# A change to a kernel

A Trainium2 kernel in Tile. Each change is traced through the code before it is run; then its result is given, and at the end why.

## The kernel

This version passes the check below.

~~~python
from contextlib import ExitStack
import numpy as np
import concourse.bass as bass
import concourse.tile as tile
from concourse import mybir
from concourse.masks import make_identity
from concourse._compat import with_exitstack
F32 = mybir.dt.float32
BF16 = mybir.dt.bfloat16
I32 = mybir.dt.int32
AF = mybir.ActivationFunctionType
ALU = mybir.AluOpType
AX = mybir.AxisListType
P = 128
BLK = 16
QW = 512
EPS = 1e-5
EXPO = 0x7F800000
LEAD = 2
NE, NM, NX = 2, 3, 2
PITCH_FF = 50000.0
PITCH_FF_LAST = 29000.0
PITCH_QK = 36000.0
PITCH_W = 20000.0
MARGIN = 600.0
CALLS = (1, 0, 0, 2)
class Pace:
    def __init__(self):
        self.now = 0.0
        self.free = {"v": 0.0, "s": 0.0, "g": 0.0}
    def on(self, engine, ns, ready=0.0):
        t = max(self.free[engine], self.now, ready) + ns
        self.free[engine] = t
        return t
    def v(self, n, ready=0.0):
        return self.on("v", n / 0.96 + 66.0, ready)
    def s(self, n, ready=0.0):
        return self.on("s", n / 1.2 + 90.0, ready)
    def g(self, n, ready=0.0):
        return self.on("g", 2.11 * n + 145.0, ready)
class Side:
    def __init__(self, pace):
        self.pace = pace
        self.streams = []
    def add(self, gen, first=False):
        self.streams.insert(0 if first else len(self.streams), [gen, 0.0, first])
    def step(self, e):
        got = next(e[0], True)
        self.streams.remove(e)
        if got is not True:
            e[1] = got + MARGIN if got else 0.0
            self.streams.insert(0 if e[2] else len(self.streams), e)
    def call(self, n):
        for e in list(self.streams):
            if e[1] <= self.pace.now and (e[2] or n > 0):
                n -= not e[2]
                self.step(e)
    def drain(self, until=lambda: False):
        while self.streams and not until():
            e = min(self.streams, key=lambda e: e[1])
            self.pace.now = max(self.pace.now, e[1]) + 100.0
            self.step(e)
class Banks:
    def __init__(self, pace, make, n):
        self.pace, self.make = pace, make
        self.free = [0.0] * n
        self.k = 0
    def want(self):
        while self.free[self.k % len(self.free)] > self.pace.now:
            yield min(self.free[self.k % len(self.free)], self.pace.now + 2000.0)
    def take(self):
        k = self.k % len(self.free)
        self.k += 1
        self.free[k] = float("inf")
        def done(t):
            self.free[k] = t + MARGIN
        return self.make(), done
@with_exitstack
def tile_attn_fp4ffn_postln(
    ctx: ExitStack,
    tc: tile.TileContext,
    x: bass.AP,
    xT: bass.AP,
    sinT: bass.AP,
    cosT: bass.AP,
    w_qk: bass.AP,
    w_v: bass.AP,
    b_qk: bass.AP,
    b_v: bass.AP,
    w_proj: bass.AP,
    b_proj: bass.AP,
    w_gate: bass.AP,
    w_up: bass.AP,
    w_down: bass.AP,
    out: bass.AP,
):
    nc = tc.nc
    B, N, C = x.shape
    DH, NR = sinT.shape
    FF = w_gate.shape[0]
    HD = DH // 2
    H = C // DH
    NG = 2
    HG = H // NG
    NT = N // P
    NQ = N // QW
    TQ = QW // P
    CC = C // P
    PRE = N - NR
    RB = PRE // QW
    FC = -(-FF // P)
    FH = FF // 2
    WR = 88
    NWR = FF // WR
    SCALE = 1.0 / float(np.sqrt(DH))
    KR = 6 * DH
    KS = KR + 3
    DV = DH + 1
    NQP, NKP, NKL = 3, 3, 9
    assert DH == BLK and HG * DH == P and NQ == 4 and FF % WR == 0 and FH <= QW
    PS = bass.MemoryType.PSUM
    pace = Pace()
    side = Side(pace)
    const = ctx.enter_context(tc.tile_pool(name="const", bufs=1))
    dram = ctx.enter_context(tc.tile_pool(name="dram", bufs=2, space=bass.MemoryType.DRAM))
    ps_e = ctx.enter_context(tc.tile_pool(name="ps_e", bufs=NE, space=PS))
    ps_m = ctx.enter_context(tc.tile_pool(name="ps_m", bufs=NM, space=PS))
    ps_o = ctx.enter_context(tc.tile_pool(name="ps_o", bufs=1, space=PS))
    ps_x = ctx.enter_context(tc.tile_pool(name="ps_x", bufs=NX, space=PS))
    banks = Banks(pace, lambda: ps_x.tile([P, QW], F32, tag="bank", name="bank"), NX)
    def mm(out, lhsT, rhs, start, stop):
        nc.tensor.matmul(out, lhsT=lhsT, rhs=rhs, start=start, stop=stop)
        n = int(np.prod(rhs.shape[1:]))
        pace.now += n / 2.4 + 2.5 if rhs.dtype == BF16 else n / 0.6 + 10.0
    def flip(out, in_, idn):
        nc.tensor.transpose(out, in_, idn)
        pace.now += 60.0 if in_.dtype == BF16 else 110.0
    wp = const.tile([P, CC, C], F32, name="wp")
    bp = const.tile([P, C], F32, name="bp")
    wgu = const.tile([P, 2, CC, FF], F32, name="wgu")
    wd = const.tile([P, FC, C], F32, name="wd")
    ident = const.tile([P, P], F32, name="ident")
    identb = const.tile([P, P], BF16, name="identb")
    nhalf = const.tile([P, 1], F32, name="nhalf")
    bvc = const.tile([P, CC], F32, name="bvc")
    qps = [const.tile([KS, N], BF16, name=f"qp{i}") for i in range(NQP)]
    kps = [const.tile([KS, N], BF16, name=f"kp{i}") for i in range(NKP)]
    vps = [const.tile([P, NT, H, DV], F32, name=f"vp{i}") for i in range(2)]
    po = ps_o.tile([P, QW], F32, name="po")
    wk = ctx.enter_context(tc.tile_pool(name="wk", bufs=2))
    pp = ctx.enter_context(tc.tile_pool(name="pp", bufs=8))
    op = ctx.enter_context(tc.tile_pool(name="op", bufs=2))
    rp = ctx.enter_context(tc.tile_pool(name="rp", bufs=2))
    fw = ctx.enter_context(tc.tile_pool(name="fw", bufs=2))
    early = ExitStack()
    ec = early.enter_context(tc.tile_pool(name="ec", bufs=1))
    ew = early.enter_context(tc.tile_pool(name="ew", bufs=2))
    T0 = RB * QW
    wqk = ec.tile([P, CC, 2, NG, P], F32, name="wqk")
    bqk = ec.tile([P, 2, NG], F32, name="bqk")
    wv = ec.tile([P, CC, C], F32, name="wv")
    cos_sb = ec.tile([P, N - T0], F32, name="cos_sb")
    sin_sb = ec.tile([P, N - T0], F32, name="sin_sb")
    def load_xT(b, blk):
        t = ew.tile([P, CC, QW], F32, tag="xt", name="xt")
        nc.sync.dma_start(
            out=t, in_=xT[b, :, blk * QW : (blk + 1) * QW].rearrange("(c p) n -> p c n", p=P)
        )
        return t
    first_xT = load_xT(0, 0)
    nc.scalar.dma_start(out=wqk, in_=w_qk.rearrange("(c p) s g m -> p c s g m", p=P))
    nc.scalar.dma_start(out=bqk, in_=b_qk)
    if PRE > T0:
        nc.gpsimd.memset(cos_sb[:, : PRE - T0], 1.0)
        nc.gpsimd.memset(sin_sb[:, : PRE - T0], 0.0)
    for src, dst in ((cosT, cos_sb), (sinT, sin_sb)):
        for half in range(2):
            nc.scalar.dma_start(
                out=dst[half * P // 2 : (half + 1) * P // 2, PRE - T0 :],
                in_=src[half * HD : (half + 1) * HD, :]
                .rearrange("(u d) n -> u d n", u=1)
                .broadcast_to([HG, HD, NR]),
            )
    nc.vector.tensor_scalar(sin_sb[: P // 2], sin_sb[: P // 2], -1.0, None, ALU.mult)
    nc.scalar.dma_start(out=wv, in_=w_v.rearrange("(c p) f -> p c f", p=P))
    nc.scalar.dma_start(out=wp, in_=w_proj.rearrange("(c p) f -> p c f", p=P))
    nc.scalar.dma_start(out=bp, in_=b_proj.partition_broadcast(P))
    nc.scalar.dma_start(out=bvc, in_=b_v.rearrange("(c p) -> p c", p=P))
    make_identity(nc, ident)
    nc.gpsimd.tensor_copy(identb, ident)
    nc.gpsimd.memset(nhalf, -0.5)
    for t in kps:
        nc.gpsimd.memset(t[KR:KS, :], 1.0)
    for t in vps:
        nc.gpsimd.memset(t[:, :, :, DH], 1.0)
    nc.vector.memset(po, 0.0)
    def quantize(src, y, rows, nb, eng=None):
        n = nb * BLK
        tt = nc.vector if eng else nc.gpsimd
        cost = pace.v if eng else pace.g
        def blocks(t):
            return t.rearrange("p (n k) -> p n k", k=BLK)
        def wide(t):
            return t[:rows].rearrange("p (n u) -> p n u", u=1).broadcast_to([rows, nb, BLK])
        sc = fw.tile([P, FF // BLK], F32, tag="sc", name="sc")[:, :nb]
        inv = fw.tile([P, FF // BLK], F32, tag="inv", name="inv")[:, :nb]
        m = fw.tile([P, FF], F32, tag="qm", name="qm")[:rows, :n]
        nc.vector.tensor_reduce(sc[:rows], blocks(src), AX.X, ALU.max, apply_absolute_value=True)
        pace.v(n)
        yield
        nc.vector.tensor_scalar(sc[:rows], sc[:rows], 1.0 / 6.0, 1e-12, ALU.mult, ALU.max)
        nc.vector.reciprocal(inv[:rows], sc[:rows])
        nc.vector.tensor_scalar(inv[:rows], inv[:rows], 1.0 - 2.0**-22, None, ALU.mult)
        t = pace.v(3 * 100)
        tt.tensor_tensor(blocks(y), blocks(src), wide(inv), ALU.mult)
        yield cost(n, t)
        nc.vector.tensor_scalar(m.bitcast(I32), y.bitcast(I32), EXPO, None, ALU.bitwise_and)
        nc.vector.tensor_scalar(m, m, 1.0, 1.5 * 2.0**22, ALU.max, ALU.mult)
        t = pace.v(n)
        tt.tensor_tensor(y, y, m, ALU.add)
        cost(n, t)
        if eng:
            yield
        tt.tensor_tensor(y, y, m, ALU.subtract)
        cost(n)
        tt.tensor_tensor(blocks(y), blocks(y), wide(sc), ALU.mult)
        yield cost(n)
    def prepare_weights():
        for m, w in enumerate((w_gate, w_up)):
            for r in range(NWR):
                start = pace.now
                nat = fw.tile([P, C], F32, tag="xr", name="wn")
                nc.sync.dma_start(out=nat[:WR], in_=w[r * WR : (r + 1) * WR, :])
                nq = fw.tile([P, FF], F32, tag="qy", name="wq")[:, :C]
                yield pace.now + 3000.0
                yield from quantize(nat[:WR], nq[:WR], WR, C // BLK)
                yield from banks.want()
                pt, done = banks.take()
                for c in range(CC):
                    flip(pt[:, c * WR : (c + 1) * WR], nq[:WR, c * P : (c + 1) * P], ident[:WR, :WR])
                nc.scalar.copy(
                    wgu[:, m, :, r * WR : (r + 1) * WR],
                    pt[:, : CC * WR].rearrange("p (c r) -> p c r", c=CC),
                )
                done(pace.s(CC * WR))
                yield start + PITCH_W
        for c in range(CC):
            nat = fw.tile([P, FF], F32, tag="h", name="wdn")
            nc.sync.dma_start(out=nat, in_=w_down[c * P : (c + 1) * P, :])
            nq = fw.tile([P, FF], F32, tag="qy", name="wdq")
            yield pace.now + 3000.0
            yield from quantize(nat, nq, P, FF // BLK)
            for f in range(FC):
                k = min(P, FF - f * P)
                yield from banks.want()
                pt, done = banks.take()
                flip(pt[:k, :P], nq[:, f * P : f * P + k], ident)
                nc.scalar.copy(wd[:k, f, c * P : (c + 1) * P], pt[:k, :P])
                done(pace.s(P))
                yield
        yield from banks.want()
        pt, done = banks.take()
        bvw = fw.tile([P, CC, P], F32, tag="c", name="bvw")
        nc.vector.tensor_copy(
            bvw, bvc.rearrange("p (c u) -> p c u", u=1).broadcast_to([P, CC, P])
        )
        for c in range(CC):
            mm(pt[:, :C], bvw[:, c, :], wp[:, c, :], c == 0, c == CC - 1)
        nc.vector.tensor_tensor(bp, pt[:, :C], bp, ALU.add)
        done(pace.v(C))
    scratch = {}
    ready = set()
    def project_qk(b, blk, g, s, xt, fast):
        tt = nc.vector if fast else nc.gpsimd
        cost = pace.v if fast else pace.g
        yield from banks.want()
        pt, done = banks.take()
        for c in range(CC):
            mm(pt, wqk[:, c, s, g, :], xt[:, c, :], c == 0, c == CC - 1)
            if c == 0:
                yield
        q = ew.tile([P, QW], F32, tag="q", name="q")
        nc.scalar.activation(q, pt, AF.Identity, bias=bqk[:, s, g : g + 1])
        t = pace.s(QW)
        done(t)
        if blk >= RB:
            cols = slice(blk * QW - T0, (blk + 1) * QW - T0)
            rot = ew.tile([P, QW], F32, tag="rot", name="rot")
            hp = P // 2
            nc.sync.dma_start(out=rot[:hp], in_=q[hp:])
            nc.sync.dma_start(out=rot[hp:], in_=q[:hp])
            yield t + 3000.0
            tt.tensor_tensor(rot, rot, sin_sb[:, cols], ALU.mult)
            cost(QW)
            tt.tensor_tensor(q, q, cos_sb[:, cols], ALU.mult)
            cost(QW)
            tt.tensor_tensor(q, q, rot, ALU.add)
            t = cost(QW)
        yield t
        part = [ew.tile([P, QW], BF16, tag=f"part{i}", name=f"part{i}") for i in range(3)]
        nc.scalar.copy(part[0], q)
        yield pace.s(QW)
        tt.tensor_tensor(q, q, part[0], ALU.subtract)
        yield cost(QW)
        nc.vector.tensor_copy(part[1], q)
        t = pace.v(QW // 2)
        tt.tensor_tensor(part[2], q, part[1], ALU.subtract)
        yield cost(QW, t)
        for i in range(3):
            for half in range(2):
                nc.sync.dma_start(
                    out=scratch[b, s][
                        i, g * HG : (g + 1) * HG, half * HD : (half + 1) * HD, blk * QW : (blk + 1) * QW
                    ],
                    in_=part[i][half * P // 2 : (half + 1) * P // 2],
                )
    def project_v(b, t, xt):
        yield from banks.want()
        pt, done = banks.take()
        for c in range(CC):
            mm(pt[:, :C], xt[:, c, t % TQ * P : (t % TQ + 1) * P], wv[:, c, :], c == 0, c == CC - 1)
        nc.scalar.copy(
            vps[b % 2][:, t, :, 0:DH], pt[:, :C].rearrange("p (h d) -> p h d", h=H)
        )
        done(pace.s(C))
        yield
    def start_batch(b):
        for s in range(2):
            scratch[b, s] = dram.tile([3, H, DH, N], BF16, tag=f"sc{s}", name=f"scratch{s}")
    def prepare(b, groups, fast=False):
        start = pace.now
        n = 0
        for g in groups:
            for blk in range(NQ):
                xt = first_xT if (b, g, blk) == (0, 0, 0) else load_xT(b, blk)
                if not fast:
                    yield start + n * PITCH_QK
                    yield pace.now + 4000.0
                for s in range(2):
                    if not fast:
                        yield start + n * PITCH_QK
                    n += 1
                    yield from project_qk(b, blk, g, s, xt, fast)
                    if g == 0 and not fast:
                        for t in range(2):
                            yield from project_v(b, blk * TQ + 2 * s + t, xt)
            ready.add((b, g))
    def prepare_v(b):
        for blk in range(NQ):
            xt = load_xT(b, blk)
            yield pace.now + 4000.0
            for t in range(TQ):
                yield from project_v(b, blk * TQ + t, xt)
    items = []
    for b in range(B):
        if b < B - 1 or B == 1:
            items += [(b, tuple((h, c) for c in range(NQ))) for h in range(H)]
        else:
            items += [
                (b, tuple((h0 + j, c) for j in range(NQ)))
                for c in range(NQ)
                for h0 in range(0, H, NQ)
            ]
    kfree = list(kps)
    rows = {}
    def load_item(i):
        b, chunks = items[i]
        qp = qps[i % NQP]
        ks = {}
        def fetch(t, s, h, cols, dst):
            sc = scratch[b, s]
            w = dst.stop - dst.start
            if s == 0:
                parts = [(0, 3, 0), (3, 2, 1), (5, 1, 2)]
            for r, k, p in parts if s == 0 else [(0, 3, None), (3, 2, None), (5, 1, None)]:
                src = sc[0:k, h, :, cols] if p is None else sc[p : p + 1, h, :, cols]
                if p is not None and k > 1:
                    src = src.broadcast_to([k, DH, w])
                nc.sync.dma_start(out=t[r * DH : (r + k) * DH, dst], in_=src)
        if chunks[0][0] == chunks[1][0]:
            fetch(qp, 0, chunks[0][0], slice(0, N), slice(0, N))
        else:
            for j, (h, c) in enumerate(chunks):
                cols = slice(c * QW, (c + 1) * QW)
                fetch(qp, 0, h, cols, slice(j * QW, (j + 1) * QW))
        for h, c in chunks:
            if h not in ks:
                ks[h] = kfree.pop(0)
                fetch(ks[h], 1, h, slice(0, N), slice(0, N))
        rows[i] = qp, [ks[h] for h, c in chunks]
    def release_item(i):
        qp, ks = rows.pop(i)
        for t in ks:
            if not any(t is u for u in kfree):
                kfree.append(t)
    def shift(qp, mx):
        neg = wk.tile([P, NT], F32, tag="neg", name="neg")
        sp = wk.tile([P, 3, NT], BF16, tag="sp", name="sp")
        nc.vector.tensor_reduce(neg, mx, AX.X, ALU.max, negate=True)
        nc.vector.tensor_copy(sp[:, 0, :], neg)
        nc.vector.tensor_tensor(neg, neg, sp[:, 0, :], ALU.subtract)
        nc.vector.tensor_copy(sp[:, 1, :], neg)
        nc.vector.tensor_tensor(sp[:, 2, :], neg, sp[:, 1, :], ALU.subtract)
        yield pace.v(300)
        yield from banks.want()
        pt, done = banks.take()
        pb = pt.bitcast(BF16)[: 3 * NT, :P]
        flip(pb, sp.rearrange("p r t -> p (r t)"), identb)
        st = wk.tile([3 * NT, P], BF16, tag="st", name="st")
        nc.scalar.copy(st, pb)
        done(pace.s(P))
        nc.sync.dma_start(out=qp[KR:KS, :].rearrange("r (t p) -> r t p", p=P), in_=st)
    def maxima():
        for i in range(len(items)):
            qp, ks = rows[i]
            mx = wk.tile([P, NT, NQ], F32, tag="mx", name="mx")
            for t in range(NT):
                for kc in range(NQ):
                    pm = ps_m.tile([P, QW], F32, tag="pm", name="pm")
                    mm(
                        pm,
                        qp[:KR, t * P : (t + 1) * P],
                        ks[t // TQ][:KR, kc * QW : (kc + 1) * QW],
                        True,
                        True,
                    )
                    nc.vector.tensor_reduce(mx[:, t, kc : kc + 1], pm, AX.X, ALU.max)
                    pace.v(QW)
                    if t == NT - 1 and kc == NQ - 1:
                        side.add(shift(qp, mx), first=True)
                    yield
    o_sb = {}
    def normalize(y, dst, key):
        st = fw.tile([P, nc.vector.BN_STATS_DIM], F32, tag=f"st{key}", name="st")
        mv = fw.tile([P, nc.vector.BN_AGGR_DIM], F32, tag=f"mv{key}", name="mv")
        rs = fw.tile([P, 1], F32, tag=f"rs{key}", name="rs")
        nc.vector.bn_stats(st, y)
        nc.vector.bn_aggr(mv, st)
        t = pace.v(C + 80)
        nc.gpsimd.tensor_scalar(rs, mv[:, 1:2], EPS, None, ALU.add)
        nc.gpsimd.tensor_tensor(rs, rs, nhalf, ALU.pow)
        pace.g(0, t)
        yield pace.g(0)
        nc.vector.tensor_scalar(dst, y, mv[:, 0:1], rs, ALU.subtract, ALU.mult)
        pace.v(C)
    def feed_forward(b, t, fast=None):
        o = o_sb[b]
        xr = fw.tile([P, C], F32, tag="xr", name="xr")
        nc.sync.dma_start(out=xr, in_=x[b, t * P : (t + 1) * P, :])
        yield from banks.want()
        pt, done = banks.take()
        for c in range(CC):
            flip(pt[:, c * P : (c + 1) * P], o[:, t, c * P : (c + 1) * P], ident)
        oT = fw.tile([P, CC, P], F32, tag="c", name="oT")
        nc.scalar.copy(oT.rearrange("p c f -> p (c f)"), pt[:, : CC * P])
        done(pace.s(C))
        yield pace.now + 2500.0
        nc.gpsimd.tensor_tensor(xr, xr, bp, ALU.add)
        yield pace.g(C)
        yield from banks.want()
        pt, done = banks.take()
        for c in range(CC):
            mm(pt[:, :C], oT[:, c, :], wp[:, c, :], c == 0, c == CC - 1)
        x2 = fw.tile([P, C], F32, tag="x2", name="x2")
        nc.vector.tensor_tensor(x2, pt[:, :C], xr, ALU.add)
        done(pace.v(C))
        yield
        yield from normalize(x2, x2, "a")
        yield
        dq = fw.tile([P, FF], F32, tag="qy", name="dq")[:, :C]
        yield from quantize(x2, dq, P, C // BLK, fast)
        yield from banks.want()
        pt, done = banks.take()
        for c in range(CC):
            flip(pt[:, c * P : (c + 1) * P], dq[:, c * P : (c + 1) * P], ident)
        xqT = fw.tile([P, CC, P], F32, tag="c", name="xqT")
        nc.scalar.copy(xqT.rearrange("p c f -> p (c f)"), pt[:, : CC * P])
        tx = pace.s(C)
        done(tx)
        yield tx
        h = fw.tile([P, FF], F32, tag="h", name="h")
        for half in range(2):
            cols = slice(half * FH, (half + 1) * FH)
            yield from banks.want()
            pg, done = banks.take()
            for c in range(CC):
                mm(pg[:, :FH], xqT[:, c, :], wgu[:, 0, c, cols], c == 0, c == CC - 1)
                if c == 0:
                    yield
            th = fw.tile([P, FH], F32, tag="th", name="th")
            nc.scalar.activation(th, pg[:, :FH], AF.Tanh, scale=0.5)
            yield pace.s(FH)
            nc.vector.scalar_tensor_tensor(th, th, 1.0, pg[:, :FH], ALU.add, ALU.mult)
            done(pace.v(FH))
            yield
            yield from banks.want()
            pu, done = banks.take()
            for c in range(CC):
                mm(pu[:, :FH], xqT[:, c, :], wgu[:, 1, c, cols], c == 0, c == CC - 1)
                if c == 0:
                    yield
            nc.vector.scalar_tensor_tensor(h[:, cols], pu[:, :FH], 0.5, th, ALU.mult, ALU.mult)
            th_done = pace.v(FH)
            done(th_done)
            yield
        hq = fw.tile([P, FF], F32, tag="qy", name="hq")
        yield from quantize(h, hq, P, FF // BLK, fast)
        hqT = fw.tile([P, FC, P], F32, tag="hqT", name="hqT")
        for f0 in range(0, FC, TQ):
            yield from banks.want()
            pt, done = banks.take()
            full = 0
            for f in range(f0, min(f0 + TQ, FC)):
                k = min(P, FF - f * P)
                cols = slice((f - f0) * P, (f - f0 + 1) * P)
                flip(pt[:k, cols], hq[:, f * P : f * P + k], ident)
                full += k == P
            nc.scalar.copy(
                hqT[:, f0 : f0 + full, :].rearrange("p f t -> p (f t)"), pt[:, : full * P]
            )
            tx = pace.s(full * P)
            if k < P:
                nc.scalar.copy(hqT[:k, f, :], pt[:k, cols])
                tx = pace.s(P)
            done(tx)
            yield
        yield tx
        yield from banks.want()
        pt, done = banks.take()
        for f in range(FC):
            k = min(P, FF - f * P)
            mm(pt[:, :C], hqT[:k, f, :], wd[:k, f, :], f == 0, f == FC - 1)
            if f == FC // 2 - 1:
                yield
        y = fw.tile([P, C], F32, tag="c", name="y")
        nc.vector.tensor_tensor(y, pt[:, :C], x2, ALU.add)
        done(pace.v(C))
        yield
        yield from normalize(y, y, "b")
        nc.sync.dma_start(out=out[b, t * P : (t + 1) * P, :], in_=y)
    ffq = []
    def feed_forwards():
        while True:
            while not ffq:
                yield pace.now + 500.0
            at, b, t = ffq.pop(0)
            if at is None:
                return
            yield at
            yield from feed_forward(b, t)
    def weigh(i, kt, prs):
        b, chunks = items[i]
        for j, (h, c) in enumerate(chunks):
            nc.tensor.matmul(
                po[32 * j : 32 * j + DV, :],
                lhsT=vps[b % 2][:, kt, h, :],
                rhs=prs[j],
                start=(kt == 0),
                stop=(kt == NT - 1),
            )
        pace.now += 1000.0
        if kt == NT - 1:
            raw = rp.tile([P, QW], F32, tag="raw", name="raw")
            nc.scalar.copy(raw, po)
            side.add(divide(i, raw, pace.s(QW)), first=True)
    def divide(i, raw, t):
        b, chunks = items[i]
        if b not in o_sb:
            o_sb[b] = op.tile([P, NT, C], F32, tag="o", name="o_sb")
        o = o_sb[b]
        yield t
        yield from banks.want()
        pt, done = banks.take()
        for t in range(TQ):
            flip(pt[:, t * P : (t + 1) * P], raw[:, t * P : (t + 1) * P], ident)
        yield
        h, c = chunks[0]
        rs = rp.tile([P, TQ, NQ, 1], F32, tag="rs", name="rs")
        if chunks[1][0] == h:
            order = "p (t j d) -> p j t d"
            dst = o[:, :, h * DH : (h + 1) * DH].rearrange("p (j t) d -> p j t d", j=NQ)
        else:
            order = "p (t j d) -> p t j d"
            dst = o[:, c * TQ : (c + 1) * TQ, h * DH : (h + NQ) * DH].rearrange(
                "p t (j d) -> p t j d", j=NQ
            )
        got = pt.rearrange(order, t=TQ, j=NQ)
        nc.vector.reciprocal(rs, got[:, :, :, DH : DH + 1])
        nc.vector.tensor_tensor(
            dst, got[:, :, :, 0:DH], rs.broadcast_to([P, TQ, NQ, DH]), ALU.mult
        )
        done(pace.v(400))
        if i == len(items) - 1:
            return
        pitch = PITCH_FF if b + 2 < B else PITCH_FF_LAST
        due = max(pace.now, ffq[-1][0] + pitch if ffq else 0.0)
        if b == B - 1 and B > 1:
            tiles = range(c * TQ, (c + 1) * TQ) if h == H - NQ else ()
        else:
            tiles = range(NT) if h == H - 1 else ()
        for k, u in enumerate(tiles):
            ffq.append((due + k * pitch, b, u))
    def chain(gens):
        for gen in gens:
            yield from gen
    def run(*gens):
        live = [[gen, 0.0] for gen in gens]
        while live:
            e = min(live, key=lambda e: e[1])
            pace.now = max(pace.now, e[1])
            got = next(e[0], True)
            if got is True:
                live.remove(e)
            else:
                e[1] = got + MARGIN if got else pace.now
    mxs = maxima()
    def need(i):
        if i >= len(items):
            return
        b, chunks = items[i]
        g = max(h for h, c in chunks) // HG
        if (b, g) not in ready:
            print("draining for", i)
            side.drain(lambda: (b, g) in ready)
        if b == B - 1 and B > 1 and len(kfree) < NQ:
            for gg in range(NG):
                if (b, gg) not in ready:
                    print("draining for", i, gg)
                    side.drain(lambda: (b, gg) in ready)
            early.close()
            late = ctx.enter_context(tc.tile_pool(name="late", bufs=1))
            for k in range(NKL):
                t = late.tile([KS, N], BF16, name=f"kl{k}")
                nc.gpsimd.memset(t[KR:KS, :], 1.0)
                kfree.append(t)
        load_item(i)
    start_batch(0)
    run(prepare(0, [0], True))
    need(0)
    side.add(prepare_v(0))
    for k in range(NT * NQ):
        next(mxs)
        pace.now += 400.0
        side.call(1)
    need(1)
    for _ in range(LEAD * NQ):
        next(mxs, None)
        pace.now += 400.0
        side.call(1)
    side.add(feed_forwards())
    side.add(feed_forwards())
    pending = None
    for i in range(len(items)):
        b, chunks = items[i]
        qp, ks = rows[i]
        if i % H == 0:
            gens = [prepare(0, [1])] if b == 0 else []
            if b + 1 < B:
                start_batch(b + 1)
                gens.append(prepare(b + 1, range(NG)))
            side.add(chain(gens))
            if b == 0:
                side.add(prepare_weights())
        for kt in range(NT):
            if kt == 1:
                need(i + 2)
            prs = []
            for j in range(NQ):
                sc = ps_e.tile([P, QW], F32, tag="sc", name="sc")
                mm(sc, ks[j][:, kt * P : (kt + 1) * P], qp[:, j * QW : (j + 1) * QW], True, True)
                pr = pp.tile([P, QW], F32, tag="pr", name="pr")
                nc.scalar.activation(pr, sc, AF.Exp, scale=SCALE)
                pace.s(QW)
                prs.append(pr)
                next(mxs, None)
                if j == 1 and pending is not None:
                    weigh(*pending)
                side.call(CALLS[j])
            pending = (i, kt, prs)
        release_item(i)
    weigh(*pending)
    ffq.append((None, 0, 0))
    ffq.append((None, 0, 0))
    side.drain()
    last = range(NT) if B == 1 else range(NT - TQ, NT)
    run(*(chain(feed_forward(B - 1, t, (t & 1) == 0) for t in last[u::2]) for u in range(2)))
def kernel(**inputs):
    import concourse.bacc as _bacc
    from concourse.bass_utils import run_bass_kernel_spmd as _run
    a = {k[len("L0_attn_") if k.startswith("L0_attn_") else len("L0_ffn_") :]: np.asarray(v)
         for k, v in inputs.items()}
    C = a["x"].shape[-1]
    DH = a["sin"].shape[-1]
    HD = DH // 2
    H = C // DH
    w_qk = a["w_qkv"][:, : 2 * C].reshape(C, 2, 2, H // 2, 2, HD).transpose(0, 1, 2, 4, 3, 5)
    b_qk = a["b_qkv"][: 2 * C].reshape(2, 2, H // 2, 2, HD).transpose(3, 2, 4, 0, 1)
    ins = {
        "x": a["x"],
        "xT": a["x"].transpose(0, 2, 1),
        "sinT": a["sin"].T,
        "cosT": a["cos"].T,
        "w_qk": w_qk.reshape(C, 2, 2, C // 2),
        "w_v": a["w_qkv"][:, 2 * C :],
        "b_qk": b_qk.reshape(C // 2, 2, 2),
        "b_v": a["b_qkv"][2 * C :],
        "w_proj": a["w_proj"],
        "b_proj": a["b_proj"],
        "w_gate": a["w_gate"],
        "w_up": a["w_up"],
        "w_down": a["w_down"],
    }
    nc = _bacc.Bacc("TRN2", target_bir_lowering=False, num_devices=1)
    arrays, args = {}, []
    for name, v in ins.items():
        v = np.ascontiguousarray(v)
        arrays[f"in_{name}_dram"] = v
        args.append(
            nc.dram_tensor(
                f"in_{name}_dram", v.shape, mybir.dt.from_np(v.dtype), kind="ExternalInput"
            ).ap()
        )
    args.append(nc.dram_tensor("out_0_dram", a["x"].shape, F32, kind="ExternalOutput").ap())
    with tile.TileContext(nc) as tc:
        tile_attn_fp4ffn_postln(tc, *args)
    r = _run(nc, [arrays], core_ids=[0])
    return r.results[0]["out_0_dram"]
~~~

## The check

Each version is built for the chip and then run in the instruction-level simulator with its race detector on. The run must end, and the outputs must be finite and agree with the reference within bounds. A version can fail by a data race, a semaphore race, a deadlock, NaN or inf, wrong values, a read of memory that it has not written, or a refusal by the build. The simulator fills memory that was never written with NaN and refuses most reads of bytes that still belong to an earlier tile. Tile gives a tile its slot at its first write; tiles of one tag take their slots in the order in which the code first writes them, while other ready work may be reordered; a deadlock over slots is found when the kernel is built. The race detector takes semaphore waits and drains, with what follows from them, as order. Queue order serves between TensorE's matmuls and transposes, except in the row-tile case below; on another engine it does not order a compute instruction's write after an earlier compute instruction's read, whatever the distance. It also counts as data races, when nothing orders them, two engines on one PSUM bank and 32-partition quadrant, reads included; two matmuls from different row tiles of one tiling mode into one bank and quadrant; and two Pool instructions in which different Q7 cores both read or both write the same 16 partitions, the cores being counted from each operand's start partition. A wait on an engine's compute instruction covers its earlier compute instructions. Most reads of SBUF or PSUM bytes last written under another tensor's name are refused, padding included.

## Change 1, to the kernel above

~~~diff
--- before.py
+++ after.py
@@ -151,7 +151,7 @@
     pp = ctx.enter_context(tc.tile_pool(name="pp", bufs=8))
     op = ctx.enter_context(tc.tile_pool(name="op", bufs=2))
     rp = ctx.enter_context(tc.tile_pool(name="rp", bufs=2))
-    fw = ctx.enter_context(tc.tile_pool(name="fw", bufs=2))
+    fw = ctx.enter_context(tc.tile_pool(name="fw", bufs=1))
     early = ExitStack()
     ec = early.enter_context(tc.tile_pool(name="ec", bufs=1))
     ew = early.enter_context(tc.tile_pool(name="ew", bufs=2))
@@ -194,7 +194,7 @@
     for t in vps:
         nc.gpsimd.memset(t[:, :, :, DH], 1.0)
     nc.vector.memset(po, 0.0)
-    def quantize(src, y, rows, nb, eng=None):
+    def quantize(u, src, y, rows, nb, eng=None):
         n = nb * BLK
         tt = nc.vector if eng else nc.gpsimd
         cost = pace.v if eng else pace.g
@@ -202,9 +202,9 @@
             return t.rearrange("p (n k) -> p n k", k=BLK)
         def wide(t):
             return t[:rows].rearrange("p (n u) -> p n u", u=1).broadcast_to([rows, nb, BLK])
-        sc = fw.tile([P, FF // BLK], F32, tag="sc", name="sc")[:, :nb]
-        inv = fw.tile([P, FF // BLK], F32, tag="inv", name="inv")[:, :nb]
-        m = fw.tile([P, FF], F32, tag="qm", name="qm")[:rows, :n]
+        sc = fw.tile([P, FF // BLK], F32, tag=f"sc{u}", name="sc")[:, :nb]
+        inv = fw.tile([P, FF // BLK], F32, tag=f"inv{u}", name="inv")[:, :nb]
+        m = fw.tile([P, FF], F32, tag=f"qm{u}", name="qm")[:rows, :n]
         nc.vector.tensor_reduce(sc[:rows], blocks(src), AX.X, ALU.max, apply_absolute_value=True)
         pace.v(n)
         yield
@@ -226,14 +226,15 @@
         tt.tensor_tensor(blocks(y), blocks(y), wide(sc), ALU.mult)
         yield cost(n)
     def prepare_weights():
+        u = 0
         for m, w in enumerate((w_gate, w_up)):
             for r in range(NWR):
                 start = pace.now
-                nat = fw.tile([P, C], F32, tag="xr", name="wn")
+                nat = fw.tile([P, C], F32, tag=f"xr{u}", name="wn")
                 nc.sync.dma_start(out=nat[:WR], in_=w[r * WR : (r + 1) * WR, :])
-                nq = fw.tile([P, FF], F32, tag="qy", name="wq")[:, :C]
+                nq = fw.tile([P, FF], F32, tag=f"qy{u}", name="wq")[:, :C]
                 yield pace.now + 3000.0
-                yield from quantize(nat[:WR], nq[:WR], WR, C // BLK)
+                yield from quantize(u, nat[:WR], nq[:WR], WR, C // BLK)
                 yield from banks.want()
                 pt, done = banks.take()
                 for c in range(CC):
@@ -245,11 +246,11 @@
                 done(pace.s(CC * WR))
                 yield start + PITCH_W
         for c in range(CC):
-            nat = fw.tile([P, FF], F32, tag="h", name="wdn")
+            nat = fw.tile([P, FF], F32, tag=f"h{u}", name="wdn")
             nc.sync.dma_start(out=nat, in_=w_down[c * P : (c + 1) * P, :])
-            nq = fw.tile([P, FF], F32, tag="qy", name="wdq")
+            nq = fw.tile([P, FF], F32, tag=f"qy{u}", name="wdq")
             yield pace.now + 3000.0
-            yield from quantize(nat, nq, P, FF // BLK)
+            yield from quantize(u, nat, nq, P, FF // BLK)
             for f in range(FC):
                 k = min(P, FF - f * P)
                 yield from banks.want()
@@ -260,7 +261,7 @@
                 yield
         yield from banks.want()
         pt, done = banks.take()
-        bvw = fw.tile([P, CC, P], F32, tag="c", name="bvw")
+        bvw = fw.tile([P, CC, P], F32, tag=f"c{u}", name="bvw")
         nc.vector.tensor_copy(
             bvw, bvc.rearrange("p (c u) -> p c u", u=1).broadcast_to([P, CC, P])
         )
@@ -430,10 +431,10 @@
                         side.add(shift(qp, mx), first=True)
                     yield
     o_sb = {}
-    def normalize(y, dst, key):
-        st = fw.tile([P, nc.vector.BN_STATS_DIM], F32, tag=f"st{key}", name="st")
-        mv = fw.tile([P, nc.vector.BN_AGGR_DIM], F32, tag=f"mv{key}", name="mv")
-        rs = fw.tile([P, 1], F32, tag=f"rs{key}", name="rs")
+    def normalize(u, y, dst):
+        st = fw.tile([P, nc.vector.BN_STATS_DIM], F32, tag=f"st{u}", name="st")
+        mv = fw.tile([P, nc.vector.BN_AGGR_DIM], F32, tag=f"mv{u}", name="mv")
+        rs = fw.tile([P, 1], F32, tag=f"rs{u}", name="rs")
         nc.vector.bn_stats(st, y)
         nc.vector.bn_aggr(mv, st)
         t = pace.v(C + 80)
@@ -443,15 +444,15 @@
         yield pace.g(0)
         nc.vector.tensor_scalar(dst, y, mv[:, 0:1], rs, ALU.subtract, ALU.mult)
         pace.v(C)
-    def feed_forward(b, t, fast=None):
+    def feed_forward(u, b, t, fast=None):
         o = o_sb[b]
-        xr = fw.tile([P, C], F32, tag="xr", name="xr")
+        xr = fw.tile([P, C], F32, tag=f"xr{u}", name="xr")
         nc.sync.dma_start(out=xr, in_=x[b, t * P : (t + 1) * P, :])
         yield from banks.want()
         pt, done = banks.take()
         for c in range(CC):
             flip(pt[:, c * P : (c + 1) * P], o[:, t, c * P : (c + 1) * P], ident)
-        oT = fw.tile([P, CC, P], F32, tag="c", name="oT")
+        oT = fw.tile([P, CC, P], F32, tag=f"c{u}", name="oT")
         nc.scalar.copy(oT.rearrange("p c f -> p (c f)"), pt[:, : CC * P])
         done(pace.s(C))
         yield pace.now + 2500.0
@@ -461,24 +462,24 @@
         pt, done = banks.take()
         for c in range(CC):
             mm(pt[:, :C], oT[:, c, :], wp[:, c, :], c == 0, c == CC - 1)
-        x2 = fw.tile([P, C], F32, tag="x2", name="x2")
+        x2 = fw.tile([P, C], F32, tag=f"x2{u}", name="x2")
         nc.vector.tensor_tensor(x2, pt[:, :C], xr, ALU.add)
         done(pace.v(C))
         yield
-        yield from normalize(x2, x2, "a")
+        yield from normalize(u, x2, x2)
         yield
-        dq = fw.tile([P, FF], F32, tag="qy", name="dq")[:, :C]
-        yield from quantize(x2, dq, P, C // BLK, fast)
+        dq = fw.tile([P, FF], F32, tag=f"qy{u}", name="dq")[:, :C]
+        yield from quantize(u, x2, dq, P, C // BLK, fast)
         yield from banks.want()
         pt, done = banks.take()
         for c in range(CC):
             flip(pt[:, c * P : (c + 1) * P], dq[:, c * P : (c + 1) * P], ident)
-        xqT = fw.tile([P, CC, P], F32, tag="c", name="xqT")
+        xqT = fw.tile([P, CC, P], F32, tag=f"c{u}", name="xqT")
         nc.scalar.copy(xqT.rearrange("p c f -> p (c f)"), pt[:, : CC * P])
         tx = pace.s(C)
         done(tx)
         yield tx
-        h = fw.tile([P, FF], F32, tag="h", name="h")
+        h = fw.tile([P, FF], F32, tag=f"h{u}", name="h")
         for half in range(2):
             cols = slice(half * FH, (half + 1) * FH)
             yield from banks.want()
@@ -487,7 +488,7 @@
                 mm(pg[:, :FH], xqT[:, c, :], wgu[:, 0, c, cols], c == 0, c == CC - 1)
                 if c == 0:
                     yield
-            th = fw.tile([P, FH], F32, tag="th", name="th")
+            th = fw.tile([P, FH], F32, tag=f"th{u}", name="th")
             nc.scalar.activation(th, pg[:, :FH], AF.Tanh, scale=0.5)
             yield pace.s(FH)
             nc.vector.scalar_tensor_tensor(th, th, 1.0, pg[:, :FH], ALU.add, ALU.mult)
@@ -503,9 +504,9 @@
             th_done = pace.v(FH)
             done(th_done)
             yield
-        hq = fw.tile([P, FF], F32, tag="qy", name="hq")
-        yield from quantize(h, hq, P, FF // BLK, fast)
-        hqT = fw.tile([P, FC, P], F32, tag="hqT", name="hqT")
+        hq = fw.tile([P, FF], F32, tag=f"qy{u}", name="hq")
+        yield from quantize(u, h, hq, P, FF // BLK, fast)
+        hqT = fw.tile([P, FC, P], F32, tag=f"hqT{u}", name="hqT")
         for f0 in range(0, FC, TQ):
             yield from banks.want()
             pt, done = banks.take()
@@ -532,14 +533,14 @@
             mm(pt[:, :C], hqT[:k, f, :], wd[:k, f, :], f == 0, f == FC - 1)
             if f == FC // 2 - 1:
                 yield
-        y = fw.tile([P, C], F32, tag="c", name="y")
+        y = fw.tile([P, C], F32, tag=f"c{u}", name="y")
         nc.vector.tensor_tensor(y, pt[:, :C], x2, ALU.add)
         done(pace.v(C))
         yield
-        yield from normalize(y, y, "b")
+        yield from normalize(u, y, y)
         nc.sync.dma_start(out=out[b, t * P : (t + 1) * P, :], in_=y)
     ffq = []
-    def feed_forwards():
+    def feed_forwards(u):
         while True:
             while not ffq:
                 yield pace.now + 500.0
@@ -547,7 +548,7 @@
             if at is None:
                 return
             yield at
-            yield from feed_forward(b, t)
+            yield from feed_forward(u, b, t)
     def weigh(i, kt, prs):
         b, chunks = items[i]
         for j, (h, c) in enumerate(chunks):
@@ -647,8 +648,8 @@
         next(mxs, None)
         pace.now += 400.0
         side.call(1)
-    side.add(feed_forwards())
-    side.add(feed_forwards())
+    side.add(feed_forwards(0))
+    side.add(feed_forwards(1))
     pending = None
     for i in range(len(items)):
         b, chunks = items[i]
@@ -683,7 +684,7 @@
     ffq.append((None, 0, 0))
     side.drain()
     last = range(NT) if B == 1 else range(NT - TQ, NT)
-    run(*(chain(feed_forward(B - 1, t, (t & 1) == 0) for t in last[u::2]) for u in range(2)))
+    run(*(chain([feed_forward(u, B - 1, t, u == 0) for t in last[u::2]]) for u in range(2)))
 def kernel(**inputs):
     import concourse.bacc as _bacc
     from concourse.bass_utils import run_bass_kernel_spmd as _run
~~~

### Trace

1. Hunks in order.
   - `fw` goes from `bufs=2` to `bufs=1`.
   - `quantize` gains a leading `u`; its tags become `sc{u}`, `inv{u}`, `qm{u}`.
   - `prepare_weights` sets `u = 0` and uses `xr0`, `qy0`, `h0`, `c0`.
   - `normalize(u, y, dst)` drops the key "a"/"b"; its tags are `st{u}`, `mv{u}`, `rs{u}`.
   - `feed_forward(u, ...)` suffixes `xr`, `c`, `x2`, `qy`, `h`, `th`, `hqT`.
   - `feed_forwards(u)` is added twice, with 0 and 1.
   - The final `run` builds lists and passes `u` and `u == 0`.
   - No PSUM tag, yield or `pace` line changes.

2. Call signatures. `quantize` is called four times: `(u, nat[:WR], nq[:WR], WR, C // BLK)`, `(u, nat, nq, P, FF // BLK)`, `(u, x2, dq, P, C // BLK, fast)` and `(u, h, hq, P, FF // BLK, fast)`. All match the new order. `normalize(u, x2, x2)` and `normalize(u, y, y)` match too. The `u=1` in the `rearrange` calls is a keyword for the pattern and does not rebind `u`. The loops in `feed_forward` bind `c`, `half`, `f0`, `f`, `k`, none of which is `u`. The loop variable `u` in `divide` is local to `divide`. Names close.

3. Space. Each former main tag had two slots of its largest shape. It now has two tags of one slot with the same largest shape, since stream 1 also makes `hq`, `h` and `y` at full size. The six small normalize tags with two slots (12 slots) become six tags with one slot. The pool shrinks, and the later `late` pool is no worse off.

4. Life of the tiles inside one stream, with one slot each. Tag `c{u}`: `oT` is written by `nc.scalar.copy` and last read by the projection matmuls `mm(pt[:, :C], oT[:, c, :], ...)`. `xqT` comes after that and is last read by the up matmuls of `half == 1`. `y` is written after the down matmuls and last read by the output DMA. The next tile's `oT` waits for that DMA, which is already in the code. No old reader comes after the new first write.

5. Tag `qy{u}`: `dq` is last read by its transposes into `pt`, and `hq` is first written in the second `quantize`, after both halves of gate and up. `hq` is last read by the six transposes (with C = 256 and FF = 704 as a plausible case, FC is 6 and the last k is 64). The next tile's `dq` is later still. Could the chain `dq` → `xqT` → `h` → `hq` hold `dq` past `hq`? No line reads `dq` after its transposes, so the wait goes backwards only.

6. Tags `sc`, `inv`, `qm`: the first `quantize` ends with `tt.tensor_tensor(blocks(y), blocks(y), wide(sc), ALU.mult)`, the last read of `sc`. `inv` and `m` are done before that. The second call's `tensor_reduce` writes `sc` afterwards. With `fast`, both reader and writer are VectorE, where queue order alone does not order the write after the read. A slot is handed over through a release that depends on all accessors of the old tile, so the ordering comes from the dependency and not from the queue. The closing fact is that the new tile is a separate allocation behind that release.

7. Tag `th{u}`: for `half = 0`, `th` is last read by the `scalar_tensor_tensor` into `h[:, cols]`. For `half = 1` the Tanh on ScalarE writes the new one. This is cross-engine, after the release. The `pg` and `pu` banks are untouched by the change. `x2{u}` lives until `y = pt + x2`, and the next tile's `x2` follows. `xr{u}` is read by the `x2` add, so the next load waits on an earlier instruction. `hqT{u}` ends at the down matmuls.

8. Merged normalize tags. Are the "a" statistics still needed when "b" is written? `nc.vector.tensor_scalar(dst, y, mv[:, 0:1], rs, ...)` is the last read in each call, and the second call begins after the down projection. `st`, `mv` and `rs` are all written by `bn_stats`, `bn_aggr` and the Pool add before they are read. The merge is sound.

9. Two streams interleave, as before. Stream 0's and stream 1's tiles no longer share any tag, so neither stream's allocation can wait on the other's slot. The remaining shared resource is the `bank` tag with `NX = 2`, where each take is followed by reads in the same stream. Do those reads need an `fw` slot held later? The `th` write reading `pg` needs the previous `th` of the same stream, finished earlier in code. `oT`, `xqT`, `hqT`, `x2` and `y` similarly need only earlier work. All waits point to earlier code, so no cycle forms.

10. `prepare_weights` and `feed_forwards(0)` both use suffix 0. Do they overlap? Then a weight tile could be live when `xr0` is first written by `feed_forward`. The weight stream is added at `i = 0`. `ffq` gets its first entry only in `divide` with `h == H - 1` for batch 0, or later. By paced time the 2·NWR = 16 gate/up tiles at `PITCH_W = 20000` take about 320 µs, plus two `w_down` tiles. An item advances `pace.now` by roughly 16·(4·430 + 1000) ≈ 43 µs, so 16 items take about 700 µs.

11. Step counts against step 10: each kt makes 1 + 0 + 0 + 2 = 3 side steps, so batch 0 gives about 768. Shared over four rotating streams that is about 190 each, against roughly 150 for the weights (about 8 per row tile, 12 per `w_down` tile, a few for `want`). Moreover `feed_forward` reads `bp`, `wgu` and `wd`, which have to be written earlier in code. The yields and `pace` calls are unchanged, so that order is the same as in the passing kernel. Only the `xr` load and `oT` before the `bp` add could fall inside an overlap, a window of a few microseconds. The count leaves hundreds.

12. Inside the weight stream: `nat` (`xr0`) is last read by the first multiply of `quantize`, and the next row's DMA waits on it. `nq` is last read by the transposes. `wdn` in `h0` and `wdq` in `qy0` run the same way, with `bvw` in `c0` last. Only `[:WR]` = 88 partitions of `nat` and `nq` are written, and `flip` reads `nq[:WR, ...]` only, so no stale bytes are read.

13. Final `run`. The list is built while the outer generator holds `u`, so each `feed_forward` receives its own `u`. A lazy inner generator would have seen `u = 1` for both; the brackets prevent it. `last` is 12..15: `u = 0` gives 12, 14 with `fast` True, `u = 1` gives 13, 15 with False, as `(t & 1) == 0` gave. `side.drain()` has ended both older streams, so suffixes do not meet. Each of the two runs one tile after the other.

14. Operands keep their engines and shapes. Pool still touches only SBUF. DMA waits on slots point to earlier reads.

15. Weighing. The riskiest new sharing is suffix 0 between the weight stream and `feed_forwards(0)`; it is closed by `tiles = range(NT) if h == H - 1 else ()`, together with the pace count. The riskiest single-slot reuse, `c{u}`, closes at the sequential reads in step 4. The forecast is a pass, with a small remainder for a slot cycle in the interleaving.

Verdict before the run: it passes the check (chance of passing: 91 in 100).

### Result

The version passed the check.

## Why change 1 passed

A near version deadlocked:

~~~text
DeadlockException: Deadlock detected!
Tile xr_43741 (needed by I-43742, InstDMACopy from kernel.py::450) is waiting for a slot of tag 'xr1' of pool 'fw' (bufs=1); all of that tag's slots are held by xr_43556.
Tile x2_43573 (needed by I-43574, InstTensorTensor from kernel.py::466) is waiting for a slot of tag 'x21' of pool 'fw' (bufs=1); all of that tag's slots are held by x2_43568.
If the tiles on a line above must be live at the same time, raise bufs= for their tag or give some of them another tag.
  line 725, in kernel: with tile.TileContext(nc) as tc:
~~~

From that version to this one:

~~~diff
--- before.py
+++ after.py
@@ -685,5 +685,5 @@
     side.drain()
     last = range(NT) if B == 1 else range(NT - TQ, NT)
-    run(*(chain(feed_forward(u, B - 1, t, (t & 1) == 0) for t in last[u::2]) for u in range(2)))
+    run(*(chain([feed_forward(u, B - 1, t, u == 0) for t in last[u::2]]) for u in range(2)))
 def kernel(**inputs):
     import concourse.bacc as _bacc
~~~

The easiest place to break is the final `run`. With `bufs=1`, its two interleaved streams are safe if each keeps its own suffix.

In `chain([feed_forward(u, B - 1, t, u == 0) for t in last[u::2]])` the list binds `u` while it is 0, then 1. The near version's inner generator reads `u` only when `run` resumes it. By then `*` has exhausted the outer generator, so both streams use `u = 1`, although `last[u::2]` was evaluated at once and still splits the tiles.

The message fits: it names only `xr1` and `x21`. `xr_43556` stays held while the add I-43574 waits for `x2_43573`, whose slot `x2_43568` holds.

The rest of the cycle is not in the message. Likely, since tiles of one tag are first written in code order, the first stream's `hq` must follow the second stream's `dq` in `qy1`. That `dq` needs the second `x2`, which needs the first `x2` released by its `y` add, which needs that `hq`.

The deciding rules are Python's late binding, one slot per tag, from `bufs=1` in the diff, and first writes of a tag in code order, from the check text. Separate suffixes leave each stream's `fw` slot waits pointing to its own earlier work.

On a chip. No chip run of this version is shown, and a pass in the simulator leaves that open.

The trace in hindsight. The forecast was right. Step 13 decided it: "A lazy inner generator would have seen `u = 1` for both".

Step 11 is false in "about 8 per row tile, 12 per `w_down` tile": apart from `want`, a row tile yields 1 + 3 + 1 = 5 times and a `w_down` tile 1 + 3 + 6 = 10, with FC = 6. The total is near 100, not 150.

FF = 704 in step 5, the 16 row tiles in step 10 and B > 1 in step 13 rest on shapes not printed. Steps 10 and 11 estimate the weight overlap. The pass settles that no slot deadlock arose in the build and no wrong value in the simulated run. Step 15 ranked that overlap above the binding of `u`, the risk that the near version shows.

To carry over. When a change gives interleaved Python generators their own single-slot tags through a suffix, check when each generator reads the suffix variable. A nested lazy generator expression can give every stream the last value.
